# A change to a kernel

A Trainium2 kernel in raw Bass. Each change is traced through the code before it is run; then its result is given, and at the end why.

## The inputs

From the reference program:

~~~python
kernel_name = 'mk_cond_seq_d2_seqx_r4_830f2a'
~~~

The reference program's inputs, by name, type and shape:

~~~text
x: float32 [8, 512, 256]
cond_256: float32 [8, 64]
L0_cond_attn_gamma_w: float32 [256, 64]
L0_cond_attn_beta_w: float32 [256, 64]
L0_cond_W_q: float32 [256, 256]
L0_cond_W_k: float32 [256, 256]
L0_cond_W_v: float32 [256, 256]
L0_cond_W_o: float32 [256, 256]
L0_cond_attn_alpha_w: float32 [256, 64]
L0_cond_ffn_gamma_w: float32 [256, 64]
L0_cond_ffn_beta_w: float32 [256, 64]
L0_cond_gate_w: float32 [1024, 256]
L0_cond_hidden_w: float32 [1024, 256]
L0_cond_out_w: float32 [256, 1024]
L0_cond_out_b: float32 [256]
L0_cond_ffn_alpha_w: float32 [256, 64]
L1_cond_norm_w: float32 [256, 64]
L1_cond_up_w: float32 [2048, 256]
L1_cond_down_w: float32 [256, 1024]
~~~

## The kernel

This version passes the check below. Parts that the changes do not touch are left out, as marked.

~~~python
from contextlib import ExitStack
import concourse.bass as bass
from concourse import mybir
F32 = mybir.dt.float32
F32R = mybir.dt.float32r
F16 = mybir.dt.float16
BF16 = mybir.dt.bfloat16
ALU = mybir.AluOpType
ACT = mybir.ActivationFunctionType
AX_X = mybir.AxisListType.X
P = 128
EPS = 1e-6
QUANT_EPS = 1e-5
ROUND = 12582912.0
def build(nc, x, cond, w, out):
    B, S, D = x.shape
    C = cond.shape[1]
    F = w["gate_w"].shape[0]
    H = 16
    DH = D // H
    SCALE = (H / D) ** 0.5
    KD = D // P
    KF = F // P
    TT = S // P
    HT = P // DH
    NPART = 3
    KROWS = 6 * DH
    VW = 2 * DH
    Q_PARTS = (0, 1, 2, 0, 1, 0)
    K_PARTS = (0, 0, 0, 1, 1, 2)
# ... lines 31 to 33 left out
    T_SQ1, T_XN1, T_XT1, T_H1, T_HH1, T_HL1 = 1, 2, 3, 4, 5, 5
    T_QK, T_V = (7, 8, 10, 11), (12, 13)
    T_MAX = 18
    GROUP = 4
    T_TURN = [T_MAX + 2 * GROUP * (g + 1) for g in range(H // GROUP)]
# ... lines 39 to 53 left out
    NG = H // GROUP
# ... lines 55 to 58 left out
    W_TURN = {T_XT1: (0, 3), T_QK[1]: (3, 8), T_QK[2]: (8, 9)}
    W_HI = {T_HH1: (0, 3), T_QK[1] + 2: (3, 8), T_QK[3] + 1: (8, 9)}
    W_LO = {T_HH1: (0, 3), T_QK[1] + 2: (3, 8), T_QK[3] + 2: (8, 9)}
    for n in range(4):
        W_TURN[T_MAX + n] = W_HI[T_MAX + n] = W_LO[T_MAX + n] = (9 + n, 10 + n)
    with ExitStack() as ctx:
# ... lines 65 to 70 left out
        parts_d = nc.dram_tensor("parts_d", (B, 2, NPART, D, S), BF16).ap()
# ... lines 72 to 80 left out
        ident = sb("ident", [P, P], F32)
# ... lines 82 to 94 left out
        xa = sb("xa", [P, TT, D])
# ... lines 96 to 106 left out
        qk3 = sb("qk3", [P, 2, NPART, S], BF16)
        v3 = sb("v3", [P, TT, H, VW])
        stack_at = nc.sbuf_base
        qst = sb("qst", [P, H, S], BF16)
        kst = sb("kst", [P, H, S], BF16)
        vst = sb("vst", [P, TT, H, VW])
        negmax = sb("negmax", [P, H, TT])
        shift32 = sb("shift32", [GROUP * TT, P])
        shift3 = sb("shift3", [GROUP * TT, NPART, P], BF16)
        oraw = sb("oraw", [P, S])
        orec = sb("orec", [P, TT, GROUP])
# ... lines 118 to 148 left out
        h32_b = qk3[:, :, :, :].rearrange("p a n t -> p (a n t)")[:, 0:2 * KD * S].bitcast(F32).rearrange("p (k t) -> p k t", k=KD)
# ... lines 150 to 152 left out
        stage_q = qst[:, :, :].rearrange("p h t -> p (h t)").bitcast(F32)
        raw_qkv = stage_q[:, 0:3 * KD * D].rearrange("p (n i) -> p n i", i=D)
        raw_gh = p32_flat[:, 0:2 * KF * D].rearrange("p (n i) -> p n i", i=D)
        raw_out = p32_flat[:, 2 * KF * D:2 * KF * D + KD * F].rearrange("p (n i) -> p n i", i=F)
        core = ps("core", [P, 4, 512])
        smb = [core[:, n, :] for n in range(2)]
        stb = [core[:, 2 + n, :] for n in range(2)]
        core_flat = core[:, :, :].rearrange("p a b -> p (a b)")
        pvb = ps("pvb", [P, 512])
        gen = [ps(f"gen{i}", [P, 512]) for i in range(3)]
        xt_bank = gen[1][:, 0:KD * P]
        down_bank = gen[1][:, D:2 * D]
        qt_bank = pvb[:, :].bitcast(BF16)
        XT_BANK, QK_BANK, V_BANK, OT_BANK, OP_BANK = (2, 0), (0, 1, 1, 2), (0, 2), (0, 1), (1, 2)
        Y_BANK = 2
        wbank = gen + [pvb]
        first_bank = [smb[0], pvb, smb[1], stb[0], stb[1], smb[0], pvb, smb[1], stb[0], pvb, gen[1], gen[0], gen[2]]
        up_bank = smb + stb
        tern_bank = [smb[n].bitcast(BF16) for n in range(2)]
        def two_banks(b, pair):
            return (0, 2) if b == B - 1 else pair
        def gh_bank(b, n):
# ... lines 175 to 181 stand in the diff
        smax_mm smax shift_t shift_c shift_st shift_ld
        st_mm exp_ pv_mm o_raw o_tr o_rec o_norm
        o_t oh ol oproj xt_ x1_ x1b sq2 ms2 rs2 xn2 xt2 h32_2 hh2 hl2
        gh_mm tanh_ u_ a_ ah a_lo y_mm yt x2_ x2_st
        wsum wsum_mm wq_ tern tern_t_ tern_c up_t up_hi up_lo
        x2_ld0 x2_ld1 x2_ld2 x2_ld3 xr_ld0 xr_ld1 xr_ld2 xr_ld3 out_st0 out_st1 out_st2 out_st3
        sq3 ms3 rs3 xn3 xt3 h32_3 hh3 hl3 g_mm v2_mm gelu hmul amax qscale q32_ qi_ q_t q_tc d_mm final
        """.split()
        s = {n: sem(n) for n in names}
        def need(eng, name, per, b, k):
            v = b * per + k
            if isinstance(v, int) and (v <= 0 or b >= B):
                return
            eng.wait_ge(s[name], v)
        def ring(b, m):
            return (b * STEPS + m) % NP_BUF
        def past(eng, b):
            if not isinstance(b, int):
                eng.sem_inc(s["past"], 1)
        def run_pipeline(eng, iteration):
            for i in range(-1, B + 1):
                iteration(i, i >= 1, 0 <= i < B, i + 1 < B)
        def timeline(i, prev, here, prep):
            there = (prep, here, prev)
# ... lines 206 to 226 left out
                    (first_half, second_half)[half % 2](tile_at(FIRST_TILE + half // 2))
        def run_after(first_half, second_half):
            for step in range(FIRST_TILE + sum(HALVES) // 2, B * TT + L_DOWN):
                first_half(tile_at(step))
                second_half(tile_at(step))
        def groups(raw, rows, kchunks, dst):
            tiles = [(r, k) for k in range(kchunks) for r in range(rows)]
            return [([raw(r, k) for r, k in tiles[4 * g:4 * g + 4]],
                     [t[:, :, :].rearrange("p k n -> p (k n)")[:, 512 * g:512 * g + 512] for t in dst])
                    for g in range(len(tiles) // 4)]
        def cols(raw):
            return lambda r, k: raw[:, r, k * P:(k + 1) * P]
        WG_QKV = groups(cols(raw_qkv), 3 * KD, KD, wqkv)
        WG = (groups(cols(raw_o), KD, KD, wo)
              + groups(cols(raw_gh), 2 * KF, KD, wgh)
              + groups(cols(raw_out), KD, KF, wout))
        assert len(first_bank) == len(WG)
        WG_UP = groups(lambda r, k: raw_up[r // KF][:, r % KF, k * P:(k + 1) * P], 2 * KF, KD, wup)
        block = ctx.enter_context(nc.Block())
        def rows_of(t, b):
# ... lines 247 to 254 stand in the diff
                need(sp, name, per, b, k)
                past(sp, b)
# ... lines 257 to 263 stand in the diff
                sp.dma_start(raw_gh[:, KF * i:KF * i + KF, :], w[f"{n}_w"].rearrange("(r p) i -> p r i", p=P)).then_inc(s[f"raw_{n}_load"], 16)
            sp.dma_start(raw_out, w["out_w"].rearrange("(r p) i -> p r i", p=P)).then_inc(s["raw_out_load"], 16)
            for i, n in enumerate(KINDS[NFIRST:]):
                sp.dma_start(cw[:, NFIRST + i, :, :], w[n].rearrange("(k p) c -> p k c", p=P)).then_inc(s["cond2_load"], 16)
            sp.dma_start(obrow[:, :], w["out_b"].rearrange("(o d) -> o d", o=1).broadcast_to([B, D])).then_inc(s["ob_load"], 16)
            def stack(b, tile):
                for n in range(2):
                    need_sp(f"parts{n}_st", 16 * KD, b, 16 * (tile + 1))
                pieces = ((0, GROUP, "stack_first"), (GROUP, HT, "stack0_ld")) if tile == 0 else ((0, HT, "stack1_ld"),)
                for h0, h1, name in pieces:
                    need_sp("st_mm", 2 * STEPS, b - 1, 4 * (tile * HT + h1))
# ... lines 275 to 285 stand in the diff
                need_sp("pv_mm", NG * KT, b - 1, NG * KT // 2 * (tile + 1))
                h0 = tile * HT
                sp.dma_start(vst[:, :, h0:h0 + HT, :],
                             v_d[bass.ds(b, 1), :, :, h0:h0 + HT, :].rearrange("o p t h w -> p (o t) (h w)")).then_inc(s[f"v{tile}_ld"], 16)
            def shift(b, g):
                n0, n1 = g * GROUP * TT, (g + 1) * GROUP * TT
                need_sp("shift_c", 4 * NG, b, 4 * (g + 1))
                sp.dma_start(shift_d[bass.ds(b, 1), :, n0:n1, :].rearrange("o n m t -> m (o n) t"), shift3[:, :, :]).then_inc(s["shift_st"], 16)
                need_sp("shift_st", 16 * (H // GROUP), b, 16 * (g + 1))
                need_sp("st_mm", 2 * STEPS, b - 1, 4 * GROUP * (g + 1))
                sp.dma_start(qst[KROWS:KROWS + NPART, g * GROUP:(g + 1) * GROUP, :],
                             shift_d[bass.ds(b, 1), :, n0:n1, :].rearrange("o n (h j) t -> (o n) h (j t)", h=GROUP)).then_inc(s["shift_ld"], 16)
            def store_parts(b, j):
                need_sp("qk_l", 2 * KD, b, j + 1)
                sp.dma_start(parts_d[bass.ds(b, 1), j % 2, :, (j // 2) * P:(j // 2 + 1) * P, :].rearrange("o n p t -> p (o n) t"),
                             qk3[:, j % 2, :, :]).then_inc(s[f"parts{j % 2}_st"], 16)
            def load_xa(b):
                need_sp("sq1", TT, b, 0)
                need_sp("xn1", TT, b, 0)
                sp.dma_start(xa[:, :, :], rows_of(x, b)).then_inc(s["xa_load"], 16)
            def load_xr(b):
                need_sp("x1_", 2, b, 0)
                if b == 0:
                    sp.wait_ge(s["row_ob"], 1)
                sp.dma_start(xr[:, :, :], rows_of(x, b)).then_inc(s["xr_load"], 16)
            def store_x2(b):
                need_sp("x2_", 2, b, 2)
                sp.dma_start(rows_of(x2_d, b), x1[:, :, :]).then_inc(s["x2_st"], 16)
            def iteration(i, prev, here, prep):
                last, nxt = i - 1, i + 1
                if i == B - 1:
                    sp.wait_ge(s["v_mm"], TT // 2 * B)
                    sp.dma_start(raw_down.rearrange("p (r i) -> p r i", i=F), w["down_w"].rearrange("(r p) i -> p r i", p=P)).then_inc(s["raw_down_load"], 16)
                if not isinstance(i, int) or i >= 2:
                    store_x2(i - 2)
                if prev:
                    need_sp("yt", 2, last, 0)
                    need_sp("x1b", 1, last, 0)
                    if last == 0:
                        sp.wait_ge(s["alpha_stored"], 16)
                    sp.dma_start(al[:, :], alpha_d[bass.ds(last, 1), :].broadcast_to([P, 3 * D])).then_inc(s["al_load"], 16)
                if here:
                    v_load(i, 1)
                    shift(i, 1)
# ... lines 330 to 336 stand in the diff
                    first_stack()
                if here:
                    shift(i, 2)
                if prep:
                    if i != -1:
                        stack(nxt, 0)
                    store_parts(nxt, 2)
                    store_parts(nxt, 3)
                    need_sp("v_h", TT // 2, nxt, TT // 2)
                    sp.dma_start(v_d[bass.ds(nxt, 1), :, :, :, :].rearrange("o p t h w -> p (o t h w)"), v3[:, :, :, :]).then_inc(s["v_st"], 16)
                if here:
                    shift(i, 3)
                if prep and i != -1:
                    v_load(nxt, 0)
                if i == -1:
                    stack(0, 1)
                    sp.wait_ge(s["cw2_t"], 1)
                    sp.wait_ge(s["wt_t"], 1)
                    v_load(0, 0)
                if prep:
                    shift(nxt, 0)
                if i == -1:
                    sp.wait_ge(s["row_ob"], 1)
                    sp.dma_start(alpha_d, arow[:, :]).then_inc(s["alpha_stored"], 16)
                if here and prep:
# ... lines 362 to 375 left out
            def load_tile(b, t):
# ... lines 377 to 379 left out
                sp.dma_start(xa[:, t, :], tile_of(x2_d, b, t)).then_inc(s[f"x2_ld{t}"], 16)
            def tile_of(t, b, n):
                return t[bass.ds(b, 1), n * P:(n + 1) * P, :].rearrange("o p d -> p (o d)")
# ... lines 383 to 400 left out
        def _(pool):
            pool.memset(ident[:, :], 0.0).then_inc(s["ident_set"], 1)
            pool.memset(ident_bf[:, :], 0.0).then_inc(s["ident_set"], 1)
            pool.wait_ge(s["ident_set"], 2)
            for m in (ident, ident_bf):
                pool.affine_select(out=m[:, :], in_=m[:, :], compare_op=ALU.not_equal, fill=1.0, base=0,
                                   pattern=[[-1, P]], channel_multiplier=1).then_inc(s["ident_set"], 1)
            pool.memset(ones[:, :], 1.0).then_inc(s["consts_set"], 1)
            pool.memset(half_pow[:, :], -0.5).then_inc(s["consts_set"], 1)
            pool.memset(v3[:, :, :, DH:VW], 1.0).then_inc(s["consts_set"], 1)
            pool.wait_ge(s["consts_set"], 3)
            def rstd(b, i):
                need(pool, f"sq{i}", TT, b, TT)
                past(pool, b)
                st = stat[:, i % 2]
                pool.tensor_scalar(st[:, 1, :], st[:, 0, :], 1.0 / D, EPS, ALU.mult, ALU.add).then_inc(s[f"ms{i}"], 1)
                need(pool, f"ms{i}", 1, b, 1)
                pool.tensor_tensor(st[:, 2, :], st[:, 1, :], half_pow[:, :], ALU.pow).then_inc(s[f"rs{i}"], 1)
            def h_lo(b, i, h):
                for k in range(1 if (b, i) == (0, 1) else KD):
                    need(pool, f"hh{i}", KD, b, k + 1)
# ... lines 422 to 427 stand in the diff
                need(pool, "al_load", 16, b, 16)
                pool.tensor_tensor(x1[:, :, :], x1[:, :, :], al[:, 2 * D:3 * D].unsqueeze(1).broadcast_to([P, TT, D]), ALU.add).then_inc(s["x1b"], 1)
            def a_low(b, n):
                need(pool, "ah", NCH, b, n + 1)
                need(pool, "y_mm", NCH, b, n - 1)
                pool.tensor_tensor(a2[1][:, n % 2, :], a32[:, n % 2, :], a2[0][:, n % 2, :].bitcast(F32), ALU.subtract).then_inc(s["a_lo"], 1)
            def iteration(i, *there):
                at, stream = timeline(i, *there)
                for z in range(STEPS):
                    for b in at(z, T_SQ1):
                        rstd(b, 1)
                    for b in at(z, T_SQ2):
                        rstd(b, 2)
                    for n, t in enumerate(T_GH):
                        for b in at(z, t + 1):
                            if b != B - 1:
                                a_low(b, n)
                    for b in at(z, T_HL1):
                        h_lo(b, 1, hp)
                    for b in at(z, T_HL2):
                        h_lo(b, 2, hs)
                    for j, t in enumerate(T_QK):
                        for b in at(z, t + 2):
                            qk_parts(b, j)
                    if isinstance(i, int) and i == -1 and z == T_V[1] + 3:
                        pool.wait_ge(s["qk_l"], 2 * KD)
                        pool.memset(kst[KROWS:KROWS + NPART, :, :], 1.0).then_inc(s["kones"], 1)
                        pool.wait_ge(s["kones"], 1)
                    for b in at(z, T_BIAS):
                        bias(b)
                    for n, t in enumerate(T_GH):
# ... lines 459 to 473 left out
                if b == 0 and t == 0:
                    pool.wait_ge(s["up_t"], len(WG_UP))
                need(pool, "q32_", TT, b, t + 1)
                need(pool, "q_t", TT, b, t - 1)
                past(pool, b)
                pool.tensor_scalar(qi[t % 2], q32[t % 2], -ROUND, 1.0, ALU.add, ALU.mult).then_inc(s["qi_"], 1)
            def first_half(at):
                for b, t in at(L_SQ3):
                    rstd_b(b, t)
                for b, t in at(L_HH3):
                    h_lo_b(b, t)
            def second_half(at):
                for b, t in at(L_Q):
                    integers(b, t)
            run_pipeline(pool, iteration)
            run_after(first_half, second_half)
        @block.scalar
        def _(act):
            def split_hi(gs, t_sem, hi_sem, banks, g0=0, g1=None):
# ... lines 493 to 498 stand in the diff
                act.wait_ge(s["cw2_t"], 1)
                act.copy(x1_flat[0:C, 0:(NSC - NFIRST) * D], core_flat[0:C, 2 * S:2 * S + (NSC - NFIRST) * D]).then_inc(s["cw2_tc"], 1)
                act.copy(cwT_rows, pvb[0:C, :]).then_inc(s["cw2_tc"], 1)
            def squares(b, i, src):
                for t in range(TT):
                    act.activation(xn[:, t, :], src[:, t, :], ACT.Square, accum_out=stat[:, i % 2, 0, t:t + 1]).then_inc(s[f"sq{i}"], 1)
            def h_hi(b, i, h):
                for k in range(KD):
                    need(act, f"h32_{i}", KD, b, k + 1)
                    act.copy(h[0][:, k, :], h32[:, k, :]).then_inc(s[f"hh{i}"], 1)
            def exp(b, m):
                for k in range(2):
                    need(act, "st_mm", 2 * STEPS, b, 2 * m + k + 1)
                    if k == 0:
                        need(act, "pv_mm", NG * KT, b, (m - NP_BUF) // 2 + 1)
                    act.activation(p32[:, ring(b, m), k * S:(k + 1) * S], stb[k], ACT.Exp, scale=SCALE).then_inc(s["exp_"], 1)
            def o_out(b, g):
                need(act, "pv_mm", NG * KT, b, KT * (g + 1))
                need(act, "o_tr", NG, b, g)
                act.copy(oraw[:, :], pvb[:, :]).then_inc(s["o_raw"], 1)
            def tanh(b, n):
                need(act, "gh_mm", NCH, b, n + 1)
                if n == 0:
                    need(act, "qk_l", 2 * KD, b + 2, 2)
                need(act, "u_", NCH, b, n - 1)
                act.activation(th[:, n % 2, :], gh_bank(b, n)[:, 0:HALF], ACT.Tanh, scale=0.5).then_inc(s["tanh_"], 1)
            def a_high(b, n):
                need(act, "a_", NCH, b, n + 1)
                need(act, "y_mm", NCH, b, n - 1)
# ... lines 528 to 542 stand in the diff
                    need(act, "o_t", KD, b, k + 1)
                    act.copy(hs[0][:, k, :], gen[two_banks(b, OT_BANK)[k]][:, :]).then_inc(s["oh"], 1)
            def iteration(i, *there):
                at, stream = timeline(i, *there)
                for z in range(STEPS):
                    for b, m in stream(z, T_PV + 1):
                        if m % (2 * KT) == 2 * KT - 1:
                            o_out(b, m // (2 * KT))
# ... lines 551 to 559 stand in the diff
                    for n, t in enumerate(T_GH):
                        for b in at(z, t + 1):
                            if b != B - 1:
                                tanh(b, n)
                    for b, m in stream(z, T_ST):
                        exp(b, m)
                    for j, t in enumerate(T_QK):
                        for b in at(z, t + 2):
                            qk_middle(b, j)
                    for b in at(z, T_OT + 1):
                        o_high(b)
                    for b in at(z, T_SQ1):
                        need(act, "xa_load", 16, b, 16)
                        need(act, "qk_l", 2 * KD, b, 0)
# ... lines 574 to 585 stand in the diff
                        need(act, "x1_", 2, b, 2)
                        need(act, "xt1", KD, b + 2, KD)
                        squares(b, 2, x1)
                    for b in at(z, T_HH2):
                        h_hi(b, 2, hs)
                    for n, t in enumerate(T_GH):
                        for b in at(z, t + 1):
                            if b != B - 1:
                                a_high(b, n)
                    for n, t in enumerate(T_GH):
                        for b in at(z, t):
                            if b == B - 1:
                                tanh(b, n)
                                a_high(b, n)
                    for n in range(len(WG_UP) // 2):
                        if i * STEPS + z == (B - 1) * STEPS + Z_UP + n:
                            split_up(n)
                    run_between(i, z, first_half, second_half)
            def split_up(n):
                for g in (2 * n, 2 * n + 1):
                    act.wait_ge(s["up_t"], g + 1)
                    act.copy(WG_UP[g][1][0], up_bank[g % 4]).then_inc(s["up_hi"], 1)
            def first_half(at):
# ... lines 609 to 615 left out
                for b, t in at(L_SQ3):
# ... lines 617 to 620 left out
                    act.activation(xn_b[:, t, :], xa[:, t, :], ACT.Square, accum_out=stat[:, 1, 0, t:t + 1]).then_inc(s["sq3"], 1)
# ... lines 622 to 633 left out
        def _(dve):
# ... lines 635 to 638 left out
            dve.wait_ge(s["tab_mm"], 1)
            nt, nf = NSC * KD, NFIRST * KD
            dve.tensor_copy(table[:, 0:nf, :].rearrange("p n b -> p (n b)"), gen[1][:, 0:nf * B]).then_inc(s["tab_copy"], 1)
            def other_tables():
                dve.wait_ge(s["tab2_mm"], 1)
                dve.tensor_copy(table[:, nf:nt - KD, :].rearrange("p n b -> p (n b)"), gen[1][:, 0:(nt - KD - nf) * B]).then_inc(s["tab2_copy"], 1)
                dve.tensor_scalar(table[:, nt - KD:nt, :].rearrange("p n b -> p (n b)"), gen[1][:, (nt - KD - nf) * B:(nt - nf) * B], 1.0, None, ALU.add).then_inc(s["tab2_copy"], 1)
                dve.wait_ge(s["row_mm"], 1)
                dve.tensor_copy(arow[:, 0:2 * D], gen[0][0:B, :]).then_inc(s["row_copy"], 1)
                dve.wait_ge(s["row_copy"], 1)
                dve.wait_ge(s["ob_load"], 16)
                dve.tensor_tensor(arow[:, 2 * D:3 * D], arow[:, D:2 * D], obrow[:, :], ALU.mult).then_inc(s["row_ob"], 1)
            def split_lo(gs, hi_sem, lo_sem, banks, g0=0, g1=None):
                for g in range(g0, len(gs) if g1 is None else g1):
                    dst = gs[g][1]
                    dve.wait_ge(s[hi_sem], g + 1)
                    dve.tensor_tensor(dst[1], banks[g % len(banks)][:, :], dst[0].bitcast(F32), ALU.subtract).then_inc(s[lo_sem], 1)
            def xnorm(b, i, src):
                need(dve, f"rs{i}", 1, b, 1)
                for t in range(TT):
                    dve.tensor_scalar(xn[:, t, :], src[:, t, :], stat[:, i % 2, 2, t:t + 1], None, ALU.mult).then_inc(s[f"xn{i}"], 1)
            def affine(b, i, gamma, beta, c):
                for k in range(KD):
                    need(dve, f"xt{i}", KD, b, k + 1)
                    scale = cur[:, c, gamma * KD + k:gamma * KD + k + 1]
                    if beta is None:
# ... lines 665 to 676 left out
            def shift_parts(b, g):
                turned = smb[0][0:GROUP * TT, 0:P]
# ... lines 679 to 687 left out
            def heads_out(b, g):
# ... lines 689 to 691 left out
                dve.reciprocal(orec[:, :, :].unsqueeze(3), pv[:, :, :, DH:DH + 1]).then_inc(s["o_rec"], 1)
# ... lines 693 to 695 left out
                dve.tensor_tensor(o[:, :, g * GROUP * DH:(g + 1) * GROUP * DH].rearrange("p q (h d) -> p q h d", d=DH), pv[:, :, :, 0:DH],
                                  orec[:, :, :].unsqueeze(3).broadcast_to([P, TT, GROUP, DH]), ALU.mult).then_inc(s["o_norm"], 1)
            def qk_rest(b, j):
                need(dve, "qk_h", 2 * KD, b, j + 1)
                dve.tensor_tensor(rest[j], gen[QK_BANK[j]][:, :], qk3[:, j % 2, 0, :], ALU.subtract).then_inc(s["qk_r"], 1)
# ... lines 701 to 704 left out
            def first_residual(b, c):
                if c == 0:
# ... lines 707 to 709 left out
                    need(dve, "qk_l", 2 * KD, b + 1, 2 * KD)
# ... lines 711 to 729 left out
            def ternary_weights(step):
# ... lines 731 to 743 left out
                if step == 4:
                    dve.wait_ge(s["wq_"], 4)
                    dve.wait_ge(s["xt2"], KD * (B - 1))
                    dve.wait_ge(s["qk_l"], 2 * KD * B)
# ... lines 748 to 756 left out
            def iteration(i, *there):
                at, stream = timeline(i, *there)
                for z in range(STEPS):
                    for c in range(2):
                        for b in at(z, T_DOWN[KF * (c + 1) - 1] + 1):
                            second_residual(b, c)
                    for b, m in stream(z, T_PV + 2):
                        if m % (2 * KT) == 2 * KT - 1:
                            heads_out(b, m // (2 * KT))
                    for g, t in enumerate(T_TURN):
                        for b in at(z, t):
                            shift_parts(b, g)
                    for b, m in stream(z, T_MAX):
                        maxima(b, 2 * m)
                    for n, t in enumerate(T_GH):
                        for b in at(z, t + 1):
                            if b != B - 1:
                                swiglu(b, n)
                    for b, m in stream(z, T_MAX):
                        maxima(b, 2 * m + 1)
                    for b in at(z, T_XN1):
                        if i == -1:
                            dve.wait_ge(s["tab_copy"], 1)
# ... lines 780 to 797 stand in the diff
                    for b in at(z, T_XN2):
                        dve.tensor_copy(cur[:, 1, :].unsqueeze(2), table[:, :, bass.ds(b, 1)]).then_inc(s["cur2_set"], 1)
                        xnorm(b, 2, x1)
                    for b in at(z, T_H2):
                        need(dve, "cur2_set", 1, b, 1)
                        need(dve, "hl1", KD, b + 2, KD)
                        affine(b, 2, 2, 3, 1)
                    for b in at(z, T_OT + 1):
                        o_low(b)
                    for j, t in enumerate(T_QK):
                        for b in at(z, t + 1):
                            qk_rest(b, j)
                    if i == -1 and z in W_LO:
                        split_lo(WG, "wt_hi", "wt_lo", first_bank, *W_LO[z])
                    if i == -1 and z == Z_REST + 3:
                        other_tables()
                    if i == 0 and z == 0:
                        dve.wait_ge(s["tab2_copy"], 2)
                    if i == B - 1 and z in Z_TERN:
                        ternary_weights(Z_TERN.index(z))
                    for n, t in enumerate(T_GH):
# ... lines 819 to 825 left out
            def norm_b(b, t):
                if t == 0:
                    need(dve, "h32_3", KD * TT, b, 0)
                    dve.tensor_copy(cur[:, 0, :].unsqueeze(2), table[:, :, bass.ds(b, 1)]).then_inc(s["cur_set"], 1)
                need(dve, "rs3", TT, b, t + 1)
                dve.tensor_scalar(xn_b[:, t, :], xa[:, t, :], stat[:, 1, 2, t:t + 1], None, ALU.mult).then_inc(s["xn3"], 1)
            def scale_b(b, t):
                if b == 0 and t == 0:
                    for n in range(2):
                        dve.wait_ge(s[f"parts{n}_st"], 16 * KD * B)
# ... lines 836 to 877 left out
                for b, t in at(L_QT):
                    q_copy(b, t)
                for b, t in at(L_H3):
                    scale_b(b, t)
                for b, t in at(0):
                    quantise(b, t)
            run_pipeline(dve, iteration)
            run_after(first_half, second_half)
        @block.tensor
        def _(pe):
            def exact(out_, terms, start=True, stop=True, **kw):
                passes = [(l[a], r[c]) for l, r in terms for a, c in ((0, 0), (0, 1), (1, 0))]
                for i, (l, r) in enumerate(passes):
                    last = pe.matmul(out_, l, r, start=start and i == 0, stop=stop and i == len(passes) - 1, **kw)
                return last
            pe.wait_ge(s["ident_set"], 4)
            pe.wait_ge(s["cond_load"], 16 * (1 + NFIRST))
            pe.transpose(gen[0][0:C, 0:B], condr[:, :], ident[0:B, 0:B]).then_inc(s["cond_t"], 1)
            for i in range(NFIRST):
# ... lines 897 to 902 stand in the diff
                for k in range(KD):
# ... lines 904 to 916 stand in the diff
                    pe.wait_ge(s["cond2_load"], 16 * (len(KINDS) - NFIRST))
                    pe.wait_ge(s["wt_lo"], len(WG))
                    for i in range(len(KINDS) - NFIRST):
                        for k in range(KD):
                            n = i * KD + k
                            to, n = (rest_t, n) if i < NSC - NFIRST else (rows_t, n - (NSC - NFIRST) * KD)
                            last = pe.transpose(to[:, n * P:(n + 1) * P], cw[:, NFIRST + i, k, :], ident[:, :])
                    last.then_inc(s["cw2_t"], 1)
                else:
                    pe.wait_ge(s["cw2_tc"], 2)
                    for i in range(NSC - NFIRST):
                        for k in range(KD):
                            n = i * KD + k
                            last = pe.matmul(gen[1][:, n * B:(n + 1) * B], cwT_rest[:, i, k * P:(k + 1) * P], condT[:, :], start=True, stop=True)
                    last.then_inc(s["tab2_mm"], 1)
                    pe.matmul(gen[0][0:B, :], condT[:, :], cwT_rows, start=True, stop=True).then_inc(s["row_mm"], 1)
            def other_weights(g0, g1):
                for g in range(g0, g1):
                    if g == 0:
# ... lines 936 to 945 left out
                    if bank in qkv_bank and bank not in first_bank[0:g]:
                        pe.wait_ge(s["qkv_lo"], qkv_bank.index(bank) + 1)
                    if bank in first_bank[0:g]:
                        pe.wait_ge(s["wt_lo"], g - first_bank[0:g][::-1].index(bank))
                    for i, a in enumerate(WG[g][0]):
                        last = pe.transpose(bank[:, i * P:(i + 1) * P], a, ident[:, :])
                    last.then_inc(s["wt_t"], 1)
            def norm_t(b, i):
                need(pe, f"xn{i}", TT, b, TT)
                for k in range(KD):
                    for t in range(TT):
                        last = pe.transpose(gen[XT_BANK[k]][:, t * P:(t + 1) * P], xn[:, t, k * P:(k + 1) * P], ident[:, :])
# ... lines 958 to 960 left out
            def scores_max(b, n):
                for first, name in ((0, "stack_first"), (TT * GROUP, "stack0_ld"), (TT * HT, "stack1_ld")):
# ... lines 963 to 968 left out
                pe.matmul(smb[n % 2], qst[0:KROWS, h, q * P:(q + 1) * P], kst[0:KROWS, h, :], start=True, stop=True).then_inc(s["smax_mm"], 1)
            def shift_turn(b, g):
                need(pe, "smax", 2 * STEPS, b, TT * GROUP * (g + 1))
                pe.transpose(smb[0][0:GROUP * TT, 0:P], negmax[:, g * GROUP:(g + 1) * GROUP, :].rearrange("p h t -> p (h t)"), ident[:, :]).then_inc(s["shift_t"], 1)
            def scores(b, m):
# ... lines 974 to 976 left out
                for k in range(2):
                    h = GROUP * g + 2 * pair + k
                    need(pe, "exp_", 2 * STEPS, b, 2 * m + k - 1)
                    last = pe.matmul(stb[k], kst[0:KROWS + NPART, h, kt * P:(kt + 1) * P], qst[0:KROWS + NPART, h, :], start=True, stop=True)
                    last.then_inc(s["st_mm"], 1)
            def weighted(b, m):
# ... lines 983 to 988 left out
                for j in range(GROUP):
                    last = pe.matmul(pvb[j * VW:(j + 1) * VW, :], vst[:, kt, GROUP * g + j, :],
                                     p32[:, ring(b, m - 1 + j // 2), (j % 2) * S:(j % 2 + 1) * S], start=(kt == 0), stop=(kt == KT - 1))
                last.then_inc(s["pv_mm"], 1)
            def turn_group(b, g):
                need(pe, "o_raw", NG, b, g + 1)
                for q in range(TT):
                    last = pe.transpose(pvb[:, q * P:(q + 1) * P], oraw[:, q * P:(q + 1) * P], ident[:, :])
                last.then_inc(s["o_tr"], 1)
            def project_qk(b, j):
                if j == 0:
                    need(pe, "hl1", KD, b, KD)
                    if b == 0:
                        pe.wait_ge(s["qkv_lo"], len(WG_QKV))
# ... lines 1003 to 1014 left out
            def turn_o(b):
# ... lines 1016 to 1018 left out
                for k in range(KD):
                    for t in range(TT):
                        last = pe.transpose(gen[two_banks(b, OT_BANK)[k]][:, t * P:(t + 1) * P], o[:, t, k * P:(k + 1) * P], ident[:, :])
# ... lines 1022 to 1070 left out
            def turn_up(n):
# ... lines 1072 to 1075 left out
                for g in (2 * n, 2 * n + 1):
                    if g >= 4:
                        pe.wait_ge(s["up_lo"], g - 3)
                    for c, a in enumerate(WG_UP[g][0]):
                        last = pe.transpose(up_bank[g % 4][:, c * P:(c + 1) * P], a, ident[:, :])
                    last.then_inc(s["up_t"], 1)
            def iteration(i, *there):
                at, stream = timeline(i, *there)
                for z in range(STEPS):
                    turned = [(b, g) for g, t in enumerate(T_TURN) for b in at(z, t)]
                    for b, g in turned:
                        shift_turn(b, g)
                    if not turned:
                        for b, m in stream(z, T_MAX):
                            scores_max(b, 2 * m)
                    for b, m in stream(z, T_ST):
                        if isinstance(b, int) and b == 0 and m == 0:
                            pe.wait_ge(s["kones"], 1)
                        scores(b, m)
                    for b, m in stream(z, T_PV):
                        if m % 4 == 3:
                            weighted(b, m - 2)
                            weighted(b, m)
                    for b, g in turned:
                        need(pe, "shift_c", 4 * NG, b, 4 * g + 2)
                        for b2, m in stream(z, T_MAX):
                            scores_max(b2, 2 * m)
                    for b, m in stream(z, T_MAX):
# ... lines 1104 to 1112 stand in the diff
                        need(pe, "v_h", TT // 2, b, 0)
# ... lines 1114 to 1119 stand in the diff
                    for j, t in enumerate(T_QK):
                        for b in at(z, t):
                            project_qk(b, j)
                    for b in at(z, T_XT2):
                        need(pe, "qk_r", 2 * KD, b + 2, 1)
                        norm_t(b, 2)
                    for j, t in enumerate(T_V):
                        for b in at(z, t):
                            project_v(b, j)
                    if i == -1 and z in W_TURN:
                        other_weights(*W_TURN[z])
                    if i == -1 and z in (Z_REST, Z_REST + 2):
                        other_tables((z - Z_REST) // 2)
                    for n, t in enumerate(T_GH):
                        for b in at(z, t):
                            gate_hidden(b, n)
                    for n, t in enumerate(T_DOWN):
                        for b in at(z, t):
                            swiglu_down(b, n)
                    for b, m in stream(z, T_PV + 1):
# ... lines 1140 to 1147 left out
            def norm_t_b(b, t):
# ... lines 1149 to 1151 left out
                for k in range(KD):
                    last = pe.transpose(xt_bank[:, k * P:(k + 1) * P], xn_b[:, t, k * P:(k + 1) * P], ident[:, :])
# ... lines 1154 to 1210 left out
~~~

## The check

Each version is built for the chip and then run in the instruction-level simulator with its race detector on. The run must end, and the outputs must be finite and agree with the reference within bounds. A version can fail by a data race, a semaphore race, a deadlock, NaN or inf, wrong values, a read of memory that it has not written, or a refusal by the build. The simulator fills memory that was never written with NaN and refuses most reads of bytes that still belong to an earlier tile.

## Change 1, to the kernel above

~~~diff
--- before.py
+++ after.py
@@ -175,7 +175,7 @@
             return gen[0] if b == B - 1 else gen[n % 2]
         qkv_bank = [smb[1], stb[0], stb[1]]
         names = """past raw_gate_load raw_hidden_load raw_out_load raw_up_load raw_down_load raw_qkv_load raw_o_load cond_load cond2_load ob_load ident_set consts_set cond_t cond_tc cw_t cw_tc cw2_t cw2_tc
-        tab_mm tab_copy tab2_mm tab2_copy stack_first qkv_t qkv_hi qkv_lo row_mm row_copy row_ob alpha_stored kones
+        tab_mm tab_copy tab2_mm tab2_copy stack_first first_qh first_qm first_kh first_km qkv_t qkv_hi qkv_lo row_mm row_copy row_ob alpha_stored kones
         wt_t wt_hi wt_lo cur_set cur2_set
         xa_load xr_load al_load sq1 ms1 rs1 xn1 xt1 h32_1 hh1 hl1
         qk_mm qk_h qk_r qk_m qk_l v_mm v_h parts0_st parts1_st v_st stack0_ld stack1_ld v0_ld v1_ld
@@ -247,8 +247,16 @@
             return t[bass.ds(b, 1), :, :].rearrange("o (t p) d -> p (o t) d", p=P)
         def stack_part(eng, st, which, parts, b, tile, h0, h1, name):
             for g, part in enumerate(parts):
-                eng.dma_start(st[g * DH:(g + 1) * DH, tile * HT + h0:tile * HT + h1, :],
-                              parts_d[bass.ds(b, 1), which, part, tile * P + h0 * DH:tile * P + h1 * DH, :].rearrange("o (h d) t -> d (o h) t", d=DH)).then_inc(s[name], 16)
+                stack_rows(eng, st, which, g, part, b, tile, h0, h1, name)
+        def stack_rows(eng, st, which, g, part, b, tile, h0, h1, name):
+            eng.dma_start(st[g * DH:(g + 1) * DH, tile * HT + h0:tile * HT + h1, :],
+                          parts_d[bass.ds(b, 1), which, part, tile * P + h0 * DH:tile * P + h1 * DH, :].rearrange("o (h d) t -> d (o h) t", d=DH)).then_inc(s[name], 16)
+        def first_part(eng, which, part, name):
+            eng.dma_start(parts_d[0, which, part, 0:P, :], qk3[:, which, part, :]).then_inc(s[name], 16)
+        def first_rows(eng, st, which, parts, part):
+            for g, p in enumerate(parts):
+                if p == part:
+                    stack_rows(eng, st, which, g, part, 0, 0, 0, GROUP, "stack_first")
         @block.sync
         def _(sp):
             def need_sp(name, per, b, k):
@@ -257,7 +265,6 @@
             sp.dma_start(condr[:, :], cond).then_inc(s["cond_load"], 16)
             for i, n in enumerate(KINDS[:NFIRST]):
                 sp.dma_start(cw[:, i, :, :], w[n].rearrange("(k p) c -> p k c", p=P)).then_inc(s["cond_load"], 16)
-            sp.dma_start(xa[:, :, :], rows_of(x, 0)).then_inc(s["xa_load"], 16)
             sp.wait_ge(s["xa_load"], 16)
             sp.dma_start(raw_o, w["W_o"].rearrange("(r p) i -> p r i", p=P)).then_inc(s["raw_o_load"], 16)
             for i, n in enumerate(("gate", "hidden")):
@@ -275,11 +282,26 @@
                     for st, which, parts in ((qst, 0, Q_PARTS), (kst, 1, K_PARTS)):
                         stack_part(sp, st, which, parts, b, tile, h0, h1, name)
             def first_stack():
+                sp.wait_ge(s["qk_h"], 1)
+                first_part(sp, 0, 0, "first_qh")
+                sp.wait_ge(s["qk_m"], 1)
+                first_part(sp, 0, 1, "first_qm")
                 sp.wait_ge(s["qkv_t"], len(WG_QKV))
+                sp.wait_ge(s["first_qh"], 16)
+                first_rows(sp, qst, 0, Q_PARTS, 0)
+                sp.wait_ge(s["qk_l"], 1)
+                first_part(sp, 0, 2, "parts0_st")
+                sp.wait_ge(s["qk_l"], 2)
+                first_part(sp, 1, 2, "parts1_st")
+                sp.wait_ge(s["first_qm"], 16)
+                first_rows(sp, qst, 0, Q_PARTS, 1)
                 sp.wait_ge(s["parts0_st"], 16)
-                stack_part(sp, qst, 0, Q_PARTS, 0, 0, 0, GROUP, "stack_first")
+                first_rows(sp, qst, 0, Q_PARTS, 2)
+                sp.wait_ge(s["parts1_st"], 16)
+                first_rows(sp, kst, 1, K_PARTS, 2)
                 stack_part(sp, qst, 0, Q_PARTS, 0, 0, GROUP, HT, "stack0_ld")
-                sp.wait_ge(s["parts1_st"], 16)
+                for name in ("first_kh", "first_km"):
+                    sp.wait_ge(s[name], 16)
                 stack_part(sp, kst, 1, K_PARTS, 0, 0, GROUP, HT, "stack0_ld")
             def v_load(b, tile):
                 need_sp("v_st", 16, b, 16)
@@ -330,7 +352,7 @@
                     load_xr(i)
                 if i + 2 < B:
                     load_xa(i + 2)
-                if prep:
+                if prep and i != -1:
                     store_parts(nxt, 0)
                     store_parts(nxt, 1)
                 if i == -1:
@@ -422,6 +444,8 @@
                     pool.tensor_tensor(h[1][:, k, :], h32[:, k, :], h[0][:, k, :].bitcast(F32), ALU.subtract).then_inc(s[f"hl{i}"], 1)
             def qk_parts(b, j):
                 need(pool, "qk_m", 2 * KD, b, j + 1)
+                if b == 0 and j >= 2:
+                    pool.wait_ge(s[f"parts{j % 2}_st"], 16)
                 pool.tensor_tensor(qk3[:, j % 2, 2, :], rest[j], qk3[:, j % 2, 1, :], ALU.subtract).then_inc(s["qk_l"], 1)
             def bias(b):
                 need(pool, "xn2", TT, b, TT)
@@ -493,6 +517,7 @@
                 for g in range(g0, len(gs) if g1 is None else g1):
                     act.wait_ge(s[t_sem], g + 1)
                     act.copy(gs[g][1][0], banks[g % len(banks)][:, :]).then_inc(s[hi_sem], 1)
+            act.dma_start(xa[:, :, :], rows_of(x, 0)).then_inc(s["xa_load"], 16)
             for i, n in enumerate(("W_q", "W_k", "W_v")):
                 act.dma_start(raw_qkv[:, KD * i:KD * i + KD, :], w[n].rearrange("(r p) i -> p r i", p=P)).then_inc(s["raw_qkv_load"], 16)
             def other_tables():
@@ -528,15 +553,26 @@
                 act.copy(a2[0][:, n % 2, :], a32[:, n % 2, :]).then_inc(s["ah"], 1)
             def qk_high(b, j):
                 need(act, "qk_mm", 2 * KD, b, j + 1)
-                need(act, f"parts{j % 2}_st", 16 * KD, b, 16 * (j // 2))
+                if b == 0 and j >= 2:
+                    act.wait_ge(s[("first_qh", "first_kh")[j % 2]], 16)
+                else:
+                    need(act, f"parts{j % 2}_st", 16 * KD, b, 16 * (j // 2))
                 act.copy(qk3[:, j % 2, 0, :], gen[QK_BANK[j]][:, :]).then_inc(s["qk_h"], 1)
+                if (b, j) == (0, 1):
+                    act.wait_ge(s["qk_h"], 2)
+                    first_part(act, 1, 0, "first_kh")
             def v_high(b, j):
                 need(act, "v_mm", TT // 2, b, j + 1)
                 need(act, "v_st", 16, b, 0)
                 act.copy(v3[:, 2 * j:2 * j + 2, :, 0:DH], gen[V_BANK[j]][:, :].rearrange("p (t h d) -> p t h d", t=2, h=H)).then_inc(s["v_h"], 1)
             def qk_middle(b, j):
                 need(act, "qk_r", 2 * KD, b, j + 1)
+                if b == 0 and j >= 2:
+                    act.wait_ge(s[("first_qm", "first_km")[j % 2]], 16)
                 act.copy(qk3[:, j % 2, 1, :], rest[j]).then_inc(s["qk_m"], 1)
+                if (b, j) == (0, 1):
+                    act.wait_ge(s["qk_m"], 2)
+                    first_part(act, 1, 1, "first_km")
             def o_high(b):
                 need(act, "gh_mm", NCH, b, 0)
                 for k in range(KD):
@@ -551,9 +587,6 @@
                     for j, t in enumerate(T_QK):
                         for b in at(z, t + 1):
                             qk_high(b, j)
-                            if b == 0 and j == 3:
-                                act.wait_ge(s["parts1_st"], 16)
-                                stack_part(act, kst, 1, K_PARTS, 0, 0, 0, GROUP, "stack_first")
                     for j, t in enumerate(T_V):
                         for b in at(z, t + 1):
                             v_high(b, j)
@@ -574,12 +607,19 @@
                         need(act, "xt2", KD, b - 3, KD)
                         squares(b, 1, xa)
                     if i == -1 and z == T_XN1:
-                        split_hi(WG_QKV, "qkv_t", "qkv_hi", qkv_bank)
+                        split_hi(WG_QKV, "qkv_t", "qkv_hi", qkv_bank, 0, 1)
                     for b in at(z, T_HH1):
                         need(act, "v_mm", TT // 2, b, 0)
                         h_hi(b, 1, hp)
+                        if b == 0:
+                            split_hi(WG_QKV, "qkv_t", "qkv_hi", qkv_bank, 1, 3)
                     if i == -1 and z in W_HI:
                         split_hi(WG, "wt_t", "wt_hi", first_bank, *W_HI[z])
+                    if i == -1 and z == T_QK[1] + 2:
+                        act.wait_ge(s["first_kh"], 16)
+                        first_rows(act, kst, 1, K_PARTS, 0)
+                        act.wait_ge(s["first_km"], 16)
+                        first_rows(act, kst, 1, K_PARTS, 1)
                     if i == -1 and z == Z_REST + 1:
                         other_tables()
                     for b in at(z, T_SQ2):
@@ -780,18 +820,16 @@
                             dve.tensor_copy(cur[:, 0, 0:nf].unsqueeze(2), table[:, 0:nf, bass.ds(b, 1)]).then_inc(s["cur_set"], 1)
                         else:
                             dve.tensor_copy(cur[:, 0, :].unsqueeze(2), table[:, :, bass.ds(b, 1)]).then_inc(s["cur_set"], 1)
+                        xnorm(b, 1, xa)
                         if i == -1:
                             split_lo(WG_QKV, "qkv_hi", "qkv_lo", qkv_bank, 0, 1)
-                        xnorm(b, 1, xa)
-                        if i == -1:
-                            split_lo(WG_QKV, "qkv_hi", "qkv_lo", qkv_bank, 1, 2)
                     for b in at(z, T_H1):
                         need(dve, "cur_set", 1, b, 1)
                         affine(b, 1, 0, 1, 0)
                         if i == -1:
-                            split_lo(WG_QKV, "qkv_hi", "qkv_lo", qkv_bank, 2, 3)
                             dve.wait_ge(s["hh1"], KD)
                             dve.tensor_tensor(hp[1][:, 1, :], h32[:, 1, :], hp[0][:, 1, :].bitcast(F32), ALU.subtract).then_inc(s["hl1"], 1)
+                            split_lo(WG_QKV, "qkv_hi", "qkv_lo", qkv_bank, 1, 3)
                     for c in range(2):
                         for b in at(z, T_OP[c] + 1):
                             first_residual(b, c)
@@ -897,6 +935,15 @@
                 for k in range(KD):
                     last = pe.transpose(core_flat[0:C, (i * KD + k) * P:(i * KD + k + 1) * P], cw[:, i, k, :], ident[:, :])
             last.then_inc(s["cw_t"], 1)
+            def transpose_weights(gs, t_sem, lo_sem, banks, g0=0, g1=None):
+                for g in range(g0, len(gs) if g1 is None else g1):
+                    if g >= len(banks):
+                        pe.wait_ge(s[lo_sem], g + 1 - len(banks))
+                    for i, a in enumerate(gs[g][0]):
+                        last = pe.transpose(banks[g % len(banks)][:, i * P:(i + 1) * P], a, ident[:, :])
+                    last.then_inc(s[t_sem], 1)
+            pe.wait_ge(s["raw_qkv_load"], 16 * 3)
+            transpose_weights(WG_QKV, "qkv_t", "qkv_lo", qkv_bank, 0, 1)
             pe.wait_ge(s["cond_tc"], 1)
             pe.wait_ge(s["cw_tc"], 1)
             for i in range(NFIRST):
@@ -904,13 +951,6 @@
                     n = i * KD + k
                     last = pe.matmul(gen[1][:, n * B:(n + 1) * B], cwT_first[:, i, k * P:(k + 1) * P], condT[:, :], start=True, stop=True)
             last.then_inc(s["tab_mm"], 1)
-            def transpose_weights(gs, t_sem, lo_sem, banks, g0=0, g1=None):
-                for g in range(g0, len(gs) if g1 is None else g1):
-                    if g >= len(banks):
-                        pe.wait_ge(s[lo_sem], g + 1 - len(banks))
-                    for i, a in enumerate(gs[g][0]):
-                        last = pe.transpose(banks[g % len(banks)][:, i * P:(i + 1) * P], a, ident[:, :])
-                    last.then_inc(s[t_sem], 1)
             def other_tables(step):
                 rest_t, rows_t = core_flat[0:C, 2 * S:4 * S], pvb[0:C, :]
                 if step == 0:
@@ -1104,9 +1144,6 @@
                         scores_max(b, 2 * m + 1)
                     for b in at(z, T_OT):
                         turn_o(b)
-                    if i == -1 and z == T_XN1:
-                        pe.wait_ge(s["raw_qkv_load"], 16 * 3)
-                        transpose_weights(WG_QKV, "qkv_t", "qkv_lo", qkv_bank)
                     if i == 0 and z == 0:
                         pe.wait_ge(s["wt_lo"], len(WG))
                     for b in at(z, T_XT1):
@@ -1114,6 +1151,8 @@
                         need(pe, "yt", 2, b - 3, 2)
                         need(pe, "ol", KD, b - 2, 1)
                         norm_t(b, 1)
+                        if b == 0:
+                            transpose_weights(WG_QKV, "qkv_t", "qkv_lo", qkv_bank, 1, 3)
                     for c in range(2):
                         for b in at(z, T_OP[c]):
                             project_o(b, c)
~~~

### Trace

1. Hunks in order.
 - a: names gain `first_qh first_qm first_kh first_km`.
 - b: `stack_part` goes through `stack_rows`; new `first_part` (qk3 to parts_d for one part) and `first_rows` (parts_d to stack, on `stack_first`).
 - c: the first `xa` load leaves SP; hunk j issues it from ACT.
 - d: `first_stack` is rewritten: q high, q middle and both low parts are stored separately, and rows follow part by part.
 - e: `store_parts(nxt, 0/1)` is skipped at i = -1.
 - f: pool `qk_parts` waits on `parts{j%2}_st` for b = 0, j >= 2.
 - k: ACT `qk_high` and `qk_middle` at b = 0, j >= 2 wait on the new semaphores; ACT stores k high and k middle.
 - l, m: the late ACT kst stack goes; it returns by part at z = T_QK[1]+2; `split_hi` of WG_QKV becomes 0..1, then 1..3.
 - n: DVE `split_lo` becomes group 0 after `xnorm`, and groups 1..3 after hl1.
 - o, p, q: PE turns qkv group 0 before the table matmuls and groups 1, 2 after `norm_t(0,1)`.

2. Sizes. Four x2_ld names give TT = 4, S = 512; `first_bank` has thirteen banks. KD = 2, D = 256, DH = 16, HT = 8, KF = 8 fit `1 + KF + KF/2 = 13`. `WG_QKV` has 3 groups, on smb[1], stb[0], stb[1].

3. PE turns group 0 into smb[1] before `cw_tc` is waited. Does that hit the cw transposes in `core_flat[0:C, ...]`? These fill NFIRST*256 columns. NFIRST is in an unseen line; `affine(b, 1, 0, 1, 0)` on the first tables needs kinds 0 and 1. With NFIRST = 2 the columns are 0..511, bank smb[0] only, and group 0 is in the next bank. The source is covered by `pe.wait_ge(s["raw_qkv_load"], 16 * 3)`, and ident by `ident_set` 4.

4. Moved `xa` load. ACT issues it before any ACT wait, so SP's `wait_ge(s["xa_load"], 16)` is met. `load_xa(1)` waits sq1 >= 4 and xn1 >= 4, so the second increment cannot mix with the first.

5. Weight chain for a cycle. DVE at T_XN1: xnorm gives xn1 = 4, then waits qkv_hi 1; ACT gives it after qkv_t 1, already issued. PE at z = 3 runs `norm_t`, then groups 1 and 2 into stb[0] and stb[1] (first use, no lo wait). DVE at z = 4: affine, wait hh1 2, hl1, then qkv_hi 2 and 3. ACT at z = 5: h_hi gives hh1 2, then the splits after qkv_t 2 and 3. Nothing in this chain waits backwards. `other_weights` reuses smb[1] at g = 2 after qkv_lo 1, stb[0] after 2, stb[1] after 3. DVE reads each bank after ACT's copy has signalled. It closes.

6. Counts on `stack_first`. Q_PARTS (0,1,2,0,1,0): part 0 gives g = 0,3,5; part 1 gives 1,4; part 2 gives 2. K_PARTS gives 3, 2, 1. That is 12 DMAs, 192, each stack row written once, as before. The `parts0_st` total for b = 0 stays 16 from the low-part store plus 16 from `store_parts(0, 2)`. The latter waits qk_l 3, which pool raises only after `parts0_st` 16, so two DMAs never share the count in flight. parts1 is the same with qk_l 4.

7. Reads of parts_d. SP reads q part 0 after first_qh 16, part 1 after first_qm 16, part 2 after parts0_st 16. ACT reads k parts 0 and 1 after first_kh and first_km; SP reads k part 2 after parts1_st, and waits for both k semaphores before the GROUP..HT rows. qst over raw_qkv is written only after `sp.wait_ge(s["qkv_t"], len(WG_QKV))`. ACT's stores follow its own copies with `wait_ge(s["qk_h"], 2)` and `wait_ge(s["qk_m"], 2)`. All producers are covered.

8. Deadlock over the parts. SP needs qk_h 1 and qk_m 1 (ACT z = 8, 9), then qk_l 1 and 2 (pool, after qk_m 1 and 2). ACT at z = 11 needs first_qh, at z = 12 first_qm and first_kh. Each is issued without needing j = 2. Pool j = 2 needs parts0_st 16, issued after qk_l 1. No cycle in the printed lines.

9. Reuse of qk3 slot 0, part by part, j = 0 to j = 2.
 - Part 0: written by `qk_high(0,2)`. Readers of the old data: the first_qh store (waited) and DVE `qk_rest(0,0)`. ACT has already passed `need(act, "qk_r", 2 * KD, 0, 1)` in `qk_middle(0,0)` at z = 9, so that closes.
 - Part 2: written by pool `qk_parts(0,2)` after parts0_st 16; its only printed b = 0 reader is that store.
 - Part 1: written by ACT `act.copy(qk3[:, j % 2, 1, :], rest[j])` at j = 2. Readers of the old data: the first_qm store, and pool's `pool.tensor_tensor(qk3[:, j % 2, 2, :], rest[j], qk3[:, j % 2, 1, :], ALU.subtract)` at j = 0.

10. Is pool's j = 0 read of part 1 ordered before that write? It signals only `qk_l` = 1. Before the change, `qk_high(0,2)` on ACT waited `parts0_st` 16, and `store_parts(0,0)` was issued after qk_l 1, so ACT's later middle copy was ordered by way of qk_l. Now:
 - `qk_high(0,2)` waits first_qh, whose store needs only qk_h 1.
 - `qk_middle(0,2)` waits `qk_r` 3 and first_qm. SP issues that store after `sp.wait_ge(s["qk_m"], 1)`, ahead of its first `sp.wait_ge(s["qk_l"], 1)`.
 - qk_r 3 comes from DVE after qk_h 3, from ACT and PE. The printed `qk_rest` has no qk_l wait.
 So ACT's write needs qk_m 1 but not qk_l 1. Pool's read also starts from qk_m 1. They are concurrent.

11. Could another edge carry qk_l to ACT? At z = 10 ACT waits wt_t 8: PE, gated by wt_lo from DVE, fed by ACT. Then come first_kh and first_km, ACT's own stores after qk_h 2 and qk_m 2. None involves pool after qk_parts(0,0). The remaining lines of `project_qk` are left out; the printed need for its bank is DVE's read of gen[1], signalled by qk_r, and no printed line there waits on qk_l.

12. Slot 1 has the same hole: `qk_middle(0,3)` waits qk_r 4 and first_km. Pool `qk_parts(0,1)` reads `qk3[:, 1, 1, :]` and signals qk_l 2, which ACT never waits for. The removed `act.wait_ge(s["parts1_st"], 16)` and the old wait in `qk_high(0,3)` both used to carry it.

13. Would finite wrong values come first? The pool subtraction is short beside the first_qm DMA, whose fixed cost the Trainium skill puts near 2 µs, and both start from qk_m 1. So pool probably finishes in time and the values stay right. The skill also describes the engines as independent processors ordered only by semaphores, so this timing is no order.

14. Other kst risk: ACT writes kst heads 0..3 earlier, at z = 10. The pool memset touches partitions 96..98 only, the rows 0..95, and ACT has waited wt_t 8 by then. No fault follows from the printed lines.

15. Weighing: counts, producers and progress close. What stays open is the write-after-read on qk3's middle part at b = 0, pool's read against ACT's j = 2 and j = 3 copies, lost when the parts store was split. It holds on every schedule unless an unprinted PE line waits on qk_l. The forecast is a data race reported by the detector.

Verdict before the run: it fails with a data race (chance of passing: 24 in 100).

### Result

The version failed with a data race.

~~~text
RaceCondition: Single-core race (core 0)
WRITE(qk3) without proper synchronization with prior op READ(qk3) which is Pool instruction #16, but this WRITE is only synchronized with Pool instructions through #15.
Prior Instruction I-1002 :  PL TensorTensor wait:S[qk_m]>=1 out=[dt.bfloat16@qk3_set+1024:[[3072, 128], [1, 512]]] in=[dt.float32@th_set:[[512, 128], [1, 512]], dt.bfloat16@qk3_set+512:[[3072, 128], [1, 512]]] op=AluOpType.subtract  update:S[qk_l]++1
Current Instruction I-1947 : ACT TensorCopy wait:S[first_qm]>=16 out=[dt.bfloat16@qk3_set+512:[[3072, 128], [1, 512]]] in=[dt.float32@xn_set:[[1024, 128], [1, 512]]]  update:S[qk_m]++1
~~~

## Trying a fix

Steps 10 and 12 found it: I-1002 is pool's j = 0 read, which raises `qk_l` to 1; I-1947 is ACT's j = 2 copy, waiting only `first_qm`. ACT needs `qk_l` 1 there, and 2 at j = 3, where slot 1 has the same hole.

~~~diff
--- before.py
+++ after.py
@@ -570,4 +570,5 @@
                 if b == 0 and j >= 2:
                     act.wait_ge(s[("first_qm", "first_km")[j % 2]], 16)
+                    act.wait_ge(s["qk_l"], j - 1)
                 act.copy(qk3[:, j % 2, 1, :], rest[j]).then_inc(s["qk_m"], 1)
                 if (b, j) == (0, 1):
~~~

The new wait puts ACT's j = 2 and j = 3 middle copies after pool's reads of the same slot. Pool reaches `qk_l` 1 and 2 from `qk_m` 1 and 2 alone, which ACT has already given, so no cycle arises. No increment changes. The remaining risk is a second fault hidden by the first, in the moved weight turns or the earlier `kst` loads, whose aliases stand partly in left-out lines. Chance of passing: 82 in 100.

The patched version passed the check.

The run confirms that the patched version passes; it was not run on a chip. The patch cures the fault and gives up only ACT's freedom to pass Pool's two reads. The cause's "waiting only `first_qm`" is false: `qk_middle` also has `need(act, "qk_r", 2 * KD, b, j + 1)`, which carries no edge from Pool's read. The j = 3 wait was not tested alone, and that the hole is there at j = 3 rests on the printed lines, since lines 1003 to 1014 of the PE code are left out.

## Why change 1 failed

The deciding rule, taken from the message, is that every overwrite needs an ordering edge from each earlier reader. One wait for the whole store used to cover all three parts, and splitting the store removed its Pool edge. The Trainium skill's architecture page calls unsynchronised access to one memory by independent engines a real hazard, so a chip is exposed too.

The trace in hindsight. The trace's forecast was right, and step 10 decided it. Step 12 is false in one phrase: "qk_l 2, which ACT never waits for". ACT has `need(act, "qk_l", 2 * KD, b, 0)` at T_SQ1, which is `qk_l` 4 for b = 1, but only after iteration -1, too late for `qk_middle(0,3)`. Its slot 1 finding stands on the printed code, and the patched version closes it. The letters in step 1 do not count the hunks: the diff has fifteen, and ACT's `xa` load, called hunk j, is in the seventh. Step 3 rested on a guessed NFIRST, and steps 10 and 11 on left-out `project_qk` lines; the message settles the latter for j = 2. The passing run settles in the simulator the doubts on banks and progress (step 8). Step 13 asks about values without the wait; the failed run stopped at the race, so neither those values nor the chip timing are shown.

To carry over. When one store's completion wait is split into waits per part, list every reader of each part, compute engines as well as DMAs, and check that the overwrite is still ordered after each, directly or through other waits. A reader covered only because the old store waited for its semaphore loses its order when nothing that the overwrite now waits for follows that read's completion.
